# A change to a kernel

A Trainium2 kernel in raw Bass. Each change is traced through the code before it is run; then its result is given, and at the end why.

## The inputs

From the reference program:

~~~python
kernel_name = 'mk_macaron_d1_jaxref_r8_8ca1bd'
~~~

The reference program's inputs, by name, type and shape:

~~~text
L0_attn_x: float32 [4, 512, 256]
L0_attn_Wq: float32 [256, 2048]
L0_attn_Wk: float32 [256, 2048]
L0_attn_Wv: float32 [256, 2048]
L0_attn_phi_scale: float32 [16, 1, 128]
L0_attn_phi_bias: float32 [16, 1, 128]
L0_attn_Wo: float32 [2048, 256]
L0_attn_bo: float32 [256]
L0_ffn_ln1_w: float32 [256]
L0_ffn_ln2_w: float32 [256]
L0_ffn_wq: float32 [256, 2048]
L0_ffn_wk: float32 [256, 2048]
L0_ffn_wv: float32 [256, 2048]
L0_ffn_wo: float32 [2048, 256]
L0_ffn_gate_w: float32 [16, 256]
L0_ffn_eg_w: float32 [16, 176, 256]
L0_ffn_eu_w: float32 [16, 176, 256]
L0_ffn_ed_w: float32 [16, 256, 176]
L0_ffn_sg_w: float32 [352, 256]
L0_ffn_su_w: float32 [352, 256]
L0_ffn_sd_w: float32 [256, 352]
~~~

## The kernel

This version passes the check below. Parts that the changes do not touch are left out, as marked.

~~~python
from contextlib import ExitStack, contextmanager
import concourse.bass as bass
from concourse import mybir
F32 = mybir.dt.float32
F32R = mybir.dt.float32r
BF16 = mybir.dt.bfloat16
ALU = mybir.AluOpType
ACT = mybir.ActivationFunctionType
AX = mybir.AxisListType
P = 128
SEQS, SEQ, D = 4, 512, 256
TOKENS = SEQS * SEQ
TILES = TOKENS // P
TPS = SEQ // P
KT = D // P
HEADS, HD = 16, 128
GROUP = 4
GROUPS = HEADS // GROUP
GW = GROUP * HD
STEPS = SEQS * GROUP
# ... lines 21 to 28 left out
WIDTH = [P * (i + 1) for i in range(TPS)]
E_AT = [sum(WIDTH[:i]) for i in range(TPS)]
E_ALL = sum(WIDTH)
DOWN = list(range(TPS - 1, -1, -1))
@contextmanager
def phase_semaphores(nc):
    held = []
    def new_sem(name):
        held.append(nc.alloc_semaphore(name=name))
# ... lines 38 to 41 left out
def product(pe, out, a_hi, a_lo, b_hi, b_lo, first, last, shared_bank=False):
    pe.matmul(out, a_hi, b_hi, start=first, stop=False, skip_group_check=shared_bank)
    pe.matmul(out, a_hi, b_lo, start=False, stop=False, skip_group_check=shared_bank)
    return pe.matmul(out, a_lo, b_hi, start=False, stop=last, skip_group_check=shared_bank)
def norm_phase(nc, tag, src, ln_out, rms, weight, hT_hi, hT_lo, ident, loads=None, add_row=None):
    with ExitStack() as ctx:
# ... lines 48 to 50 left out
        def sem(name):
            return new_sem(f"{tag}_{name}")
# ... lines 53 to 58 left out
        BANKS = 4
        tp = ctx.enter_context(nc.psum_tensor(f"{tag}_tp", [P, BANKS, 512], F32))
# ... lines 61 to 66 left out
        normed = sem("normed")
# ... lines 68 to 80 left out
        def _(sp):
            for dst, src_dram in loads or []:
                sp.dma_start(dst, src_dram).then_inc(loaded, 16)
            if n_loads:
                sp.wait_ge(loaded, 16 * n_loads)
        @block.vector
        def _(dve):
            dve.sem_inc(split_done, BANKS)
            if n_loads:
                dve.wait_ge(loaded, 16 * n_loads)
            if ln:
# ... lines 92 to 97 left out
                dve.tensor_scalar(var, mv[:, :, 1], LN_EPS, None, ALU.add).then_inc(var_ready, 1)
# ... lines 99 to 101 left out
                for t in range(TILES):
                    dve.tensor_scalar(ln_dst[:, t, :], src[:, t, :], mv[:, t, 0:1], rstd[:, t:t + 1],
                                      ALU.subtract, ALU.mult).then_inc(normed, 1)
            if rms:
                dve.wait_ge(squared, TILES)
                dve.tensor_scalar(ms, squares[:, :], 1.0 / D, RMS_EPS, ALU.mult, ALU.add).then_inc(ms_ready, 1)
# ... lines 108 to 110 left out
            if add_row is not None:
                dve.wait_ge(normed, TILES)
                dve.tensor_tensor(src[:, :, :], src[:, :, :],
                                  add_row.unsqueeze(1).to_broadcast([P, TILES, D]), ALU.add).then_inc(rstd_ready, 1)
# ... lines 115 to 121 left out
            for b in range(SEQS):
                if rms and b + 1 < SEQS:
                    scaled(b + 1)
                for k in range(KT):
                    n = KT * b + k
                    dve.wait_ge(hi_done, n + 1)
                    bank = tp[:, n % BANKS, :]
                    at = slice(SEQ * b, SEQ * b + SEQ)
                    if weight is None:
                        dve.tensor_tensor(hT_lo[:, k, at], bank, hT_hi[:, k, at].bitcast(F32),
                                          ALU.subtract).then_inc(split_done, 1)
                    else:
                        dve.scalar_tensor_tensor(out=hT_lo[:, k, at], in0=bank, scalar=weight[:, k:k + 1],
                                                 in1=hT_hi[:, k, at].bitcast(F32), op0=ALU.mult,
                                                 op1=ALU.subtract).then_inc(split_done, 1)
        @block.scalar
        def _(act):
# ... lines 139 to 141 left out
            if rms:
                for t in range(TILES):
                    if ln:
                        act.wait_ge(normed, t + 1)
                    act.activation(z[:, t, :], (ln_out if ln else src)[:, t, :], ACT.Square,
                                   accum_out=squares[:, t:t + 1]).then_inc(squared, 1)
                act.wait_ge(ms_ready, 1)
                act.activation(rms_std, ms, ACT.Sqrt).then_inc(rms_std_ready, 1)
            for b in range(SEQS):
                for k in range(KT):
                    n = KT * b + k
                    act.wait_ge(turned, n + 1)
                    act.activation(hT_hi[:, k, SEQ * b:SEQ * b + SEQ], tp[:, n % BANKS, :], ACT.Copy,
                                   scale=1.0 if weight is None else weight[:, k:k + 1]).then_inc(hi_done, 1)
        @block.tensor
        def _(pe):
            for b in range(SEQS):
                if rms:
                    pe.wait_ge(z_ready, b + 1)
                else:
                    pe.wait_ge(normed, TPS * b + TPS)
                for k in range(KT):
                    n = KT * b + k
                    pe.wait_ge(split_done, n + 1)
                    for i in range(TPS):
                        last = pe.transpose(tp[:, n % BANKS, P * i:P * i + P],
                                            z[:, TPS * b + i, P * k:P * k + P], ident[:, :])
                    last.then_inc(turned, 1)
def projection_order():
    order = [("q", 0), ("k", 0)] + [("v", 0, t) for t in range(TPS)]
# ... lines 172 to 188 stand in the diff
    with ExitStack() as ctx:
        new_sem = ctx.enter_context(phase_semaphores(nc))
        def sb(name, shape, dt=F32):
            return ctx.enter_context(nc.sbuf_tensor(f"{tag}_{name}", shape, dt))
        def ps(name, banks):
            return ctx.enter_context(nc.psum_tensor(f"{tag}_{name}", [P, banks, 512], F32))
        def sem(name):
            return new_sem(f"{tag}_{name}")
        raw_qk = sb("raw_qk", [P, 2, 2, KT, HD])
        raw_vo = sb("raw_vo", [P, KT * GW])
        raw_v = raw_vo[:, :].rearrange("p (k n) -> p k n", k=KT)
        raw_o = raw_vo[:, :].rearrange("p (h d) -> p h d", h=GROUP)
        wqk_hi, wqk_lo = (sb(f"wqk_{s}", [P, 2, KT, GW], F32R) for s in ("hi", "lo"))
        wv_hi, wv_lo = (sb(f"wv_{s}", [P, KT, GW], F32R) for s in ("hi", "lo"))
        wo_hi, wo_lo = (sb(f"wo_{s}", [P, GROUP, D], F32R) for s in ("hi", "lo"))
        qk_hi, qk_lo = (sb(f"qk_{s}", [P, 2, 2, SEQ], F32R) for s in ("hi", "lo"))
        v_hi, v_lo = (sb(f"v_{s}", [P, 2, TPS, GW], F32R) for s in ("hi", "lo"))
        e = sb("e", [P, 2, E_ALL])
        pt_hi, pt_lo = (sb(f"pt_{s}", [P, E_ALL], F32R) for s in ("hi", "lo"))
        ao_hi, ao_lo = (sb(f"ao_{s}", [P, GROUP, SEQ], F32R) for s in ("hi", "lo"))
        nmax = sb("nmax", [P, 2, TPS])
        den = sb("den", [P, 2, 2, TPS])
        rden = sb("rden", [P, 2, 2, TPS])
        if linear:
            loc = sb("loc", [P, 2, TPS, P])
            phi_hi, phi_lo = (sb(f"phi_{s}", [P, 2, 2, SEQ], F32R) for s in ("hi", "lo"))
            phi_sc = sb("phi_sc", [P, 2, GROUP])
            exp_z = sb("exp_z", [P, 2, SEQ])
            relu_z = sb("relu_z", [P, 2, SEQ])
        proj_ps = ps("proj_ps", PROJ_BANKS)
# ... lines 219 to 225 stand in the diff
        proj_done = sem("proj_done")
        proj_hi = sem("proj_hi")
        proj_split = sem("proj_split")
        s_done = sem("s_done")
        max_done = sem("max_done")
        exp_done = sem("exp_done")
        rden_done = sem("rden_done")
        normed = sem("normed")
        t_done = sem("t_done")
        t_hi = sem("t_hi")
        t_split = sem("t_split")
# ... lines 237 to 244 stand in the diff
            local_done = sem("local_done")
            a_read = sem("a_read")
            phi_done = sem("phi_done")
            phi_step = sem("phi_step")
            pool_step = sem("pool_step")
        block = ctx.enter_context(nc.Block())
        @block.sync
        def _(sp):
            with sp.Fori(0, GROUPS) as g:
# ... lines 254 to 260 stand in the diff
                    if piece == "v":
                        sp.dma_start(raw_v, wv_dram[:, :, bass.ds(g * GW, GW)]).then_inc(done, 16)
                    elif piece == "o":
                        sp.dma_start(raw_o, wo_dram[:, bass.ds(g * GROUP, GROUP), :]).then_inc(done, 16)
                    else:
                        h = int(piece[2])
                        for j, w in enumerate((wq_dram, wk_dram)):
                            sp.dma_start(raw_qk[:, h % 2, j, :, :],
                                         w[:, :, bass.ds(g * GW + HD * h, HD)]).then_inc(done, 16)
        def piece_views(piece):
# ... lines 271 to 275 left out
            at = slice(HD * h, HD * h + HD)
            return [(raw_qk[:, h % 2, j, :, :], wqk_hi[:, j, :, at], wqk_lo[:, j, :, at]) for j in range(2)]
        @block.gpsimd
        def _(pool):
            pool.sem_inc(w_split, NP)
            def weights_lo(g, p):
                pool.wait_ge(w_hi_done, NP * g + p + 1)
                for raw, hi, lo in piece_views(PIECES[p]):
                    last = pool.tensor_tensor(lo, raw, hi.bitcast(F32), ALU.subtract)
                last.then_inc(w_split, 1)
            def normalise(g, n):
                buf = n % 2
                pool.wait_ge(rden_done, STEPS * g + n + 1)
                if linear:
                    pool.tensor_tensor(loc[:, buf, :, :], loc[:, buf, :, :],
                                       rden[:, buf, 0, :].unsqueeze(2).to_broadcast([P, TPS, P]),
                                       ALU.mult).then_inc(pool_step, 1)
                for i in DOWN:
                    w = e[:, buf, E_AT[i]:E_AT[i] + WIDTH[i]]
                    last = pool.tensor_tensor(w, w, rden[:, buf, int(linear), i:i + 1].to_broadcast([P, WIDTH[i]]),
                                              ALU.mult)
                    if linear:
                        last.then_inc(pool_step, 1)
                if linear:
                    pool.wait_ge(pool_step, (1 + TPS) * (STEPS * g + n + 1))
                    for i in DOWN:
                        w = e[:, buf, E_AT[i] + P * i:E_AT[i] + P * i + P]
                        last = pool.tensor_tensor(w, w, loc[:, buf, i, :], ALU.add)
                last.then_inc(normed, 1)
            with pool.Fori(0, GROUPS) as g:
                for p in range(3):
                    weights_lo(g, p)
                for n in range(STEPS):
                    if n < NP - 3:
                        weights_lo(g, 3 + n)
                    normalise(g, n)
# ... lines 312 to 323 stand in the diff
                    at = slice(SEQ * b + P * t, SEQ * b + P * t + P)
                    for k in range(KT):
                        last = product(pe, out, hT_hi[:, k, at], hT_lo[:, k, at], wv_hi[:, k, :], wv_lo[:, k, :],
                                       k == 0, k == KT - 1)
                else:
                    j, (b, h) = "qk".index(unit[0]), divmod(unit[1], GROUP)
                    if b == 0:
                        pe.wait_ge(w_split, NP + NP * g + PIECES.index(f"qk{h}") + 1)
                    cols, at = slice(HD * h, HD * h + HD), slice(SEQ * b, SEQ * b + SEQ)
                    for k in range(KT):
# ... lines 334 to 366 stand in the diff
                    at = slice(P * i, P * i + P)
# ... lines 368 to 445 stand in the diff
                piece = PIECES[p]
# ... lines 447 to 453 stand in the diff
                    act.wait_ge(proj_done, PROJS * g + PROJ_AT[("k", STEPS - GROUP + int(piece[2]))] + 1)
                for raw, hi, _ in piece_views(piece):
                    last = act.activation(hi, raw, ACT.Copy)
                last.then_inc(w_hi_done, 1)
            def project_hi(g, unit):
                u = PROJ_AT[unit]
                bank = proj_ps[:, u % PROJ_BANKS, :]
                act.wait_ge(proj_done, PROJS + PROJS * g + u + 1)
                if unit[0] == "v":
                    last = act.activation(v_hi[:, unit[1] % 2, unit[2], :], bank, ACT.Copy)
                else:
                    j, n = "qk".index(unit[0]), unit[1]
                    last = act.activation(qk_hi[:, j, n % 2, :], bank, ACT.Copy, scale=SCALE if j == 0 else 1.0)
                    if linear:
                        act.wait_ge(phi_done, 2 * (STEPS * g + n) + j + 1)
                        act.wait_ge(phi_loaded, 32 * (g + 1))
                        s, c = (phi_sc[:, i, n % GROUP:n % GROUP + 1] for i in range(2))
# ... lines 471 to 493 stand in the diff
            with act.Fori(0, GROUPS) as g:
                weights_hi(g, 0)
                weights_hi(g, 1)
                project_hi(g, ("q", 0))
                project_hi(g, ("k", 0))
                weights_hi(g, 2)
# ... lines 500 to 545 stand in the diff
                    return
                j, n = "qk".index(unit[0]), unit[1]
                at = (slice(None), j, n % 2, slice(None))
                if j == 0:
                    dve.scalar_tensor_tensor(out=qk_lo[at], in0=bank, scalar=SCALE, in1=qk_hi[at].bitcast(F32),
                                             op0=ALU.mult, op1=ALU.subtract).then_inc(proj_split, 1)
                else:
                    dve.tensor_tensor(qk_lo[at], bank, qk_hi[at].bitcast(F32), ALU.subtract).then_inc(proj_split, 1)
                if linear:
                    u = 2 * n + j
                    dve.scalar_tensor_tensor(out=relu_z[:, j, :], in0=exp_z[:, j, :], scalar=1.0, in1=relu_z[:, j, :],
                                             op0=ALU.min, op1=ALU.add).then_inc(phi_step, 1)
                    dve.wait_ge(phi_step, 4 * STEPS * g + 2 * u + 1)
                    dve.tensor_scalar(phi_hi[at], relu_z[:, j, :], 10.0, None, ALU.min).then_inc(phi_step, 1)
                    dve.wait_ge(phi_step, 4 * STEPS * g + 2 * u + 2)
# ... lines 561 to 655 stand in the diff
        new_sem = ctx.enter_context(phase_semaphores(nc))
        def sb(name, shape, dt=F32):
            return ctx.enter_context(nc.sbuf_tensor(f"{tag}_{name}", shape, dt))
        def sem(name):
            return new_sem(f"{tag}_{name}")
        gate = sb("gate", [P, KT, EXPERTS])
# ... lines 662 to 680 left out
        shifted_done, exp_done, cw_ready, turned, copied = (
            sem("shifted_done"), sem("exp_done"), sem("cw_ready"), sem("turned"), sem("copied"))
        block = ctx.enter_context(nc.Block())
        @block.sync
        def _(sp):
            sp.dma_start(gate[:, :, :], gate_dram).then_inc(loaded, 16)
        @block.tensor
        def _(pe):
            pe.wait_ge(split, 2)
            for t in range(TILES):
                for k in range(KT):
                    last = product(pe, logits[:, t, :], tT_hi[:, k, P * t:P * t + P], tT_lo[:, k, P * t:P * t + P],
# ... lines 693 to 695 left out
            for t in range(TILES):
                last = pe.transpose(cw_ps[0:CW_ROWS, t // 8, P * (t % 8):P * (t % 8) + P], cw3[:, t, :], ident_bf[:, :])
            last.then_inc(turned, 1)
        @block.scalar
        def _(act):
            act.wait_ge(shifted_done, 1)
            act.activation(ex[:, :, :], shifted[:, :, :], ACT.Exp).then_inc(exp_done, 1)
        @block.vector
        def _(dve):
# ... lines 705 to 709 left out
            dve.tensor_tensor(gate_lo[:, :, :], gate[:, :, :], gate_hi[:, :, :].bitcast(F32),
                              ALU.subtract).then_inc(split, 1)
# ... lines 712 to 717 left out
            dve.tensor_reduce(rowmax[:, :], logits[:, :, :], AX.X, ALU.max).then_inc(vec, 1)
            dve.wait_ge(vec, 2)
            dve.tensor_tensor(shifted[:, :, :], logits[:, :, :], spread(rowmax), ALU.subtract).then_inc(shifted_done, 1)
            dve.wait_ge(exp_done, 1)
            dve.tensor_reduce(rowsum[:, :], ex[:, :, :], AX.X, ALU.add).then_inc(vec, 1)
# ... lines 723 to 725 left out
            dve.tensor_tensor(probs[:, :, 0:EXPERTS], ex[:, :, :], spread(rsum), ALU.mult).then_inc(vec, 1)
# ... lines 727 to 738 left out
            dve.tensor_tensor(sel[:, :, :], probs[:, :, 0:EXPERTS], rest[:, :, 0:EXPERTS],
                              ALU.subtract).then_inc(vec, 1)
            dve.wait_ge(vec, 10)
            dve.tensor_reduce(topsum[:, :], sel[:, :, :], AX.X, ALU.add).then_inc(vec, 1)
# ... lines 743 to 745 left out
            dve.tensor_tensor(cw[:, :, :], sel[:, :, :], spread(rtop), ALU.mult).then_inc(vec, 1)
# ... lines 747 to 750 left out
            dve.tensor_tensor(left1[:, :, :], cw[:, :, :], parts[0], ALU.subtract).then_inc(vec, 1)
# ... lines 752 to 754 left out
            dve.tensor_tensor(left2[:, :, :], left1[:, :, :], parts[1], ALU.subtract).then_inc(vec, 1)
# ... lines 756 to 760 left out
def experts_phase(nc, tag, tT_hi, tT_lo, cwT, sel_dram, w_dram, y, x, out_dram):
    up_dram, down_dram = w_dram
    sel_words = sel_dram.bitcast(F32)
    with ExitStack() as ctx:
# ... lines 765 to 767 left out
        def ps(name, banks):
            return ctx.enter_context(nc.psum_tensor(f"{tag}_{name}", [P, banks, 512], F32))
        def sem(name):
            return new_sem(f"{tag}_{name}")
# ... lines 772 to 797 left out
        def _(sp):
            with sp.Fori(0, CHUNK_GROUPS) as g:
                for c in range(CPG):
                    sp.wait_ge(w_split, CPG * g + c + 1)
# ... lines 802 to 804 left out
                    sp.dma_start(raw_dn[:, c, :], down_dram[bass.ds(g * (CPG * P) + c * P, P), :]).then_inc(raw_loaded[c], 16)
                for c in range(CPG):
                    sp.wait_ge(dn_done, UNITS * g + CPG * (SEQS - 1) + c + 1)
                    sp.dma_start(sel_bf[:, c, :].bitcast(F32),
                                 sel_words[:, bass.ds(g * (CPG * P // 2) + c * P // 2, P // 2)]).then_inc(sel_loaded[c], 16)
            if out_dram is not None:
                for b in range(SEQS):
                    sp.wait_ge(x_added, b + 1)
                    sp.dma_start(out_dram[:, TPS * b:TPS * b + TPS, :],
                                 x[:, TPS * b:TPS * b + TPS, :]).then_inc(stored, 16)
                sp.wait_ge(stored, 16 * SEQS)
        @block.gpsimd
        def _(pool):
            pool.sem_inc(w_split, CPG)
            with pool.Fori(0, CHUNK_GROUPS) as g:
                for c in range(CPG):
                    pool.wait_ge(w_hi_done, CPG * g + c + 1)
                    pool.tensor_tensor(up_lo[:, c], raw_up[:, c], up_hi[:, c].bitcast(F32), ALU.subtract)
                    pool.tensor_tensor(dn_lo[:, c, :], raw_dn[:, c, :], dn_hi[:, c, :].bitcast(F32),
                                       ALU.subtract).then_inc(w_split, 1)
        @block.tensor
        def _(pe):
            pe.sem_inc(dn_done, UNITS)
            def up(g, k):
# ... lines 829 to 833 left out
                at = slice(SEQ * b, SEQ * b + SEQ)
# ... lines 835 to 838 left out
                pe.matmul(cw_ps[:, k % 2, :], sel_bf[:, c, :], cwT[:, at], start=True, stop=True).then_inc(up_done, 1)
            def down(g, k):
                b, c = divmod(k, CPG)
                pe.wait_ge(hh_split, UNITS * g + k + 1)
                if c == 0:
                    pe.wait_ge(y_added, 2 * SEQS * g + 2 * b + 2)
                for t in range(TPS):
                    at = slice(P * t, P * t + P)
# ... lines 847 to 857 left out
        def _(act):
            def weights_hi(g, c):
                act.wait_ge(raw_loaded[c], 48 * (g + 1))
                act.wait_ge(dn_done, UNITS * g + CPG * (SEQS - 1) + c + 1)
                act.activation(up_hi[:, c], raw_up[:, c], ACT.Copy)
                act.activation(dn_hi[:, c, :], raw_dn[:, c, :], ACT.Copy).then_inc(w_hi_done, 1)
            with act.Fori(0, CHUNK_GROUPS) as g:
                weights_hi(g, 0)
                for k in range(UNITS):
# ... lines 867 to 871 left out
                    act.activation(hh_hi[:, k % 2, :], hh[:, k % 2, :], ACT.Copy).then_inc(hh_hi_done, 1)
        @block.vector
        def _(dve):
            dve.sem_inc(gated, 2)
            dve.sem_inc(y_added, 2)
            def add_down(g, b, m):
                t = TPS * b + 2 * m
                dve.tensor_tensor(y[:, t:t + 2, :], dn_ps[:, m, :].rearrange("p (t d) -> p t d", d=D),
                                  y[:, t:t + 2, :], ALU.add).then_inc(y_added, 1)
# ... lines 881 to 897 left out
            for b in range(SEQS):
                at = slice(TPS * b, TPS * b + TPS)
                dve.scalar_tensor_tensor(out=x[:, at, :], in0=y[:, at, :], scalar=0.5, in1=x[:, at, :],
                                         op0=ALU.mult, op1=ALU.add).then_inc(x_added, 1)
def macaron_kernel(nc, x_in, Wq, Wk, Wv, phi_scale_in, phi_bias_in, Wo, bo_in, ln1_in, ln2_in, wq, wk, wv, wo,
                   gate_w, eg_w, eu_w, ed_w, ident_in, ident_bf_in, causal_in, local_in, block_mask_in, sel_in, out):
    with ExitStack() as ctx:
        def sb(name, shape, dt=F32):
            return ctx.enter_context(nc.sbuf_tensor(name, shape, dt))
        ident = sb("ident", [P, P])
        ident_bf = sb("ident_bf", [P, P], BF16)
        causal_bf = sb("causal_bf", [P, P], BF16)
# ... lines 910 to 934 left out
        with ExitStack() as inner:
# ... lines 936 to 938 left out
            block_mask = sbi("block_mask", [P, SEQ])
# ... lines 940 to 946 left out
def kernel(**inputs):
# ... lines 948 to 962 left out
    block_mask = np.ones((P, SEQ), np.float32)
# ... lines 964 to 986 left out
    args = [nc.dram_tensor(name, a.shape, mybir.dt.from_np(a.dtype), kind="ExternalInput").ap()
            for name, a in arrays.items()]
    args.append(nc.dram_tensor("out", (TOKENS, D), F32, kind="ExternalOutput").ap())
# ... lines 990 to 992 left out
~~~

## The check

Each version is built for the chip and then run in the instruction-level simulator with its race detector on. The run must end, and the outputs must be finite and agree with the reference within bounds. A version can fail by a data race, a semaphore race, a deadlock, NaN or inf, wrong values, a read of memory that it has not written, or a refusal by the build. The simulator fills memory that was never written with NaN and refuses most reads of bytes that still belong to an earlier tile.

## Change 1, to the kernel above

~~~diff
--- before.py
+++ after.py
@@ -172,17 +172,29 @@
     for n in range(STEPS):
         if n + 1 < STEPS:
             order += [("q", n + 1), ("k", n + 1)]
-        if n // GROUP + 1 < SEQS:
-            order.append(("v", n // GROUP + 1, n % GROUP))
-    return order
+        order += extra_units(n)
+    return order + [("o", SEQS - 1, m) for m in range(2)]
+def extra_units(n):
+    b, h = divmod(n, GROUP)
+    return ([("v", b + 1, h)] if b + 1 < SEQS else []) + ([("o", b - 1, m) for m in range(2)] if h == 1 and b else [])
 PROJ = projection_order()
 PROJ_AT = {unit: u for u, unit in enumerate(PROJ)}
 PROJS = len(PROJ)
+SPLIT = [unit for unit in PROJ if unit[0] != "o"]
+SPLIT_AT = {unit: u for u, unit in enumerate(SPLIT)}
+SPLITS = len(SPLIT)
 PIECES = ["qk0", "v", "qk1", "qk2", "qk3", "o"]
 NP = len(PIECES)
-PROJ_BANKS, S_BANKS, T_BANKS = 2, 2, 2
+PROJ_BANKS, S_BANKS, T_BANKS = 2, 2, 3
+S_UNITS = [[3], [2], [1, 0]]
+SU = len(S_UNITS)
+T_UNITS = [[0], [1], [2, 3]]
+TU = len(T_UNITS)
 PT_AT = [sum(SEQ - P * i for i in range(j)) for j in range(TPS)]
 LOADS = [("qk0", 4), ("qk1", 5), ("v", 6), ("qk2", NP + 1), ("qk3", NP + 3), ("o", NP + 2)]
+def turned_columns(tiles):
+    w = sum(SEQ - P * j for j in tiles)
+    return slice(PT_AT[tiles[0]], PT_AT[tiles[0]] + w), w
 def attention_phase(nc, tag, linear, hT_hi, hT_lo, acc, w_dram, consts):
     wq_dram, wk_dram, wv_dram, wo_dram = w_dram
     ident, ident_bf, causal_bf, local_bf, block_mask, phi_scale, phi_bias = consts
@@ -219,7 +231,6 @@
         s_ps = ps("s_ps", S_BANKS)
         t_ps = ps("t_ps", T_BANKS)
         pv_ps = ps("pv_ps", 1)
-        o_ps = ps("o_ps", 1)
         raw_loaded = [sem(f"raw_{p}") for p in PIECES]
         w_hi_done = sem("w_hi_done")
         w_split = sem("w_split")
@@ -237,8 +248,6 @@
         pv_done = sem("pv_done")
         ao_hi_done = sem("ao_hi_done")
         ao_split = sem("ao_split")
-        o_done = sem("o_done")
-        o_added = sem("o_added")
         dve_step = sem("dve_step")
         if linear:
             phi_loaded = sem("phi_loaded")
@@ -254,7 +263,7 @@
                 for piece, count in LOADS:
                     done = raw_loaded[PIECES.index(piece)]
                     if linear and piece == "qk2":
-                        sp.wait_ge(proj_hi, PROJS * g + PROJ_AT[("k", STEPS - 1)] + 1)
+                        sp.wait_ge(proj_hi, SPLITS * g + SPLIT_AT[("k", STEPS - 1)] + 1)
                         for j, a in enumerate((phi_scale, phi_bias)):
                             sp.dma_start(phi_sc[:, j, :], a[:, bass.ds(g * GROUP, GROUP)]).then_inc(phi_loaded, 16)
                     sp.wait_ge(w_split, NP * g + count)
@@ -312,12 +321,13 @@
         @block.tensor
         def _(pe):
             pe.sem_inc(proj_done, PROJS)
-            pe.sem_inc(o_done, 2 * SEQS)
             def project(g, unit):
                 u = PROJ_AT[unit]
                 out = proj_ps[:, u % PROJ_BANKS, :]
                 pe.wait_ge(proj_split, PROJS * g + u + 1)
-                if unit[0] == "v":
+                if unit[0] == "o":
+                    last = out_project(g, unit[1], unit[2], out)
+                elif unit[0] == "v":
                     _, b, t = unit
                     if unit == ("v", 0, 0):
                         pe.wait_ge(w_split, NP + NP * g + PIECES.index("v") + 1)
@@ -334,33 +344,34 @@
                         last = product(pe, out, wqk_hi[:, j, k, cols], wqk_lo[:, j, k, cols],
                                        hT_hi[:, k, at], hT_lo[:, k, at], k == 0, k == KT - 1)
                 last.then_inc(proj_done, 1)
-            def free_s_bank(g, n, slot):
+            def scores(g, n, unit):
+                buf = n % 2
+                bank = s_ps[:, (unit + (SU + 1) * n + 1 if linear else unit + SU * n) % S_BANKS, :]
                 if not linear:
-                    pe.wait_ge(exp_done, TPS * STEPS * g + TPS * n + slot + 1)
-                elif slot == 2:
+                    pe.wait_ge(exp_done, SU * (STEPS * g + n) + unit + 1)
+                elif S_UNITS[unit] == [2]:
                     pe.wait_ge(exp_done, STEPS * g + n + 1)
                 else:
-                    pe.wait_ge(a_read, TPS * STEPS * g + TPS * n + [3, 4, 0, 5, 6][slot])
-            def scores(g, n, i, slot):
-                buf = n % 2
-                units = (TPS + int(linear)) * n + slot
-                out = s_ps[:, units % S_BANKS, 0:WIDTH[i]]
-                free_s_bank(g, n, slot)
+                    pe.wait_ge(a_read, SU * (STEPS * g + n) + (SU if unit == 0 else SU + 1))
                 a_hi, a_lo = (phi_hi, phi_lo) if linear else (qk_hi, qk_lo)
                 if linear:
                     pe.wait_ge(phi_done, 2 + 2 * (STEPS * g + n) + 2)
                 else:
                     pe.wait_ge(proj_split, PROJ_BANKS + PROJS * g + PROJ_AT[("k", n)] + 1)
-                at = slice(P * i, P * i + P)
-                last = product(pe, out, a_hi[:, 0, buf, at], a_lo[:, 0, buf, at],
-                               a_hi[:, 1, buf, 0:WIDTH[i]], a_lo[:, 1, buf, 0:WIDTH[i]], True, linear)
-                if not linear:
-                    last = pe.matmul(out[:, P * i:P * i + P], ident_bf[:, :], causal_bf[:, :], start=False, stop=True)
+                start = 0
+                for i in S_UNITS[unit]:
+                    at, out = slice(P * i, P * i + P), bank[:, start:start + WIDTH[i]]
+                    last = product(pe, out, a_hi[:, 0, buf, at], a_lo[:, 0, buf, at],
+                                   a_hi[:, 1, buf, 0:WIDTH[i]], a_lo[:, 1, buf, 0:WIDTH[i]], True, linear)
+                    if not linear:
+                        last = pe.matmul(out[:, P * i:P * i + P], ident_bf[:, :], causal_bf[:, :],
+                                         start=False, stop=True)
+                    start += WIDTH[i]
                 last.then_inc(s_done, 1)
             def local_scores(g, n):
                 buf = n % 2
-                out = s_ps[:, (TPS + 1) * n % S_BANKS, :]
-                free_s_bank(g, n, 0)
+                out = s_ps[:, (SU + 1) * n % S_BANKS, :]
+                pe.wait_ge(a_read, SU * (STEPS * g + n) + SU - 1)
                 pe.wait_ge(proj_split, PROJ_BANKS + PROJS * g + PROJ_AT[("k", n)] + 1)
                 pe.matmul(out, ident_bf[:, :], local_bf[:, :], start=True, stop=False)
                 for i in range(TPS):
@@ -368,78 +379,66 @@
                     last = product(pe, out[:, at], qk_hi[:, 0, buf, at], qk_lo[:, 0, buf, at],
                                    qk_hi[:, 1, buf, at], qk_lo[:, 1, buf, at], False, i == TPS - 1)
                 last.then_inc(local_done, 1)
-            def turn(g, n, j):
-                if j == 0:
-                    pe.wait_ge(normed, STEPS * g + n + 1)
-                pe.wait_ge(t_split, TPS * (STEPS * g + n) + j + 1)
-                for i in range(j, TPS):
-                    last = pe.transpose(t_ps[:, j % T_BANKS, P * (i - j):P * (i - j) + P],
-                                        e[:, n % 2, E_AT[i] + P * j:E_AT[i] + P * j + P], ident[:, :])
-                last.then_inc(t_done, 1)
-            def times_v(g, n, j):
+            def turn(g, n):
+                pe.wait_ge(normed, STEPS * g + n + 1)
+                for unit, tiles in enumerate(T_UNITS):
+                    pe.wait_ge(t_split, TU * (STEPS * g + n) + unit + 1)
+                    for j in tiles:
+                        for i in range(j, TPS):
+                            start = PT_AT[j] - PT_AT[tiles[0]] + P * (i - j)
+                            last = pe.transpose(t_ps[:, unit, start:start + P],
+                                                e[:, n % 2, E_AT[i] + P * j:E_AT[i] + P * j + P], ident[:, :])
+                    last.then_inc(t_done, 1)
+            def times_v(g, n):
                 b, h = divmod(n, GROUP)
-                if j == 0:
-                    pe.wait_ge(ao_split, STEPS * g + n + 1)
-                    pe.wait_ge(proj_split, PROJ_BANKS + PROJS * g + PROJ_AT[("v", b, TPS - 1)] + 1)
-                pe.wait_ge(t_split, T_BANKS + TPS * (STEPS * g + n) + j + 1)
-                cols, w = slice(HD * h, HD * h + HD), SEQ - P * j
-                last = product(pe, pv_ps[:, 0, P * j:SEQ], v_hi[:, b % 2, j, cols], v_lo[:, b % 2, j, cols],
-                               pt_hi[:, PT_AT[j]:PT_AT[j] + w], pt_lo[:, PT_AT[j]:PT_AT[j] + w], j == 0, j == TPS - 1)
-                if j == TPS - 1:
-                    last.then_inc(pv_done, 1)
-            def out_project(g, b, m):
+                pe.wait_ge(ao_split, STEPS * g + n + 1)
+                pe.wait_ge(proj_split, PROJ_BANKS + PROJS * g + PROJ_AT[("v", b, TPS - 1)] + 1)
+                cols = slice(HD * h, HD * h + HD)
+                for unit, tiles in enumerate(T_UNITS):
+                    pe.wait_ge(t_split, T_BANKS + TU * (STEPS * g + n) + unit + 1)
+                    for j in tiles:
+                        at = slice(PT_AT[j], PT_AT[j] + SEQ - P * j)
+                        last = product(pe, pv_ps[:, 0, P * j:SEQ], v_hi[:, b % 2, j, cols], v_lo[:, b % 2, j, cols],
+                                       pt_hi[:, at], pt_lo[:, at], j == 0, j == TPS - 1)
+                last.then_inc(pv_done, 1)
+            def out_project(g, b, m, bank):
                 if b == 0 and m == 0:
                     pe.wait_ge(w_split, NP + NP * g + PIECES.index("o") + 1)
                 pe.wait_ge(ao_split, 1 + STEPS * g + GROUP * b + GROUP)
-                pe.wait_ge(o_added, 2 * SEQS * g + 2 * b + m + 1)
                 for half in range(2):
                     at = slice(P * (2 * m + half), P * (2 * m + half) + P)
                     for h in range(GROUP):
-                        last = product(pe, o_ps[:, 0, D * half:D * half + D], ao_hi[:, h, at], ao_lo[:, h, at],
+                        last = product(pe, bank[:, D * half:D * half + D], ao_hi[:, h, at], ao_lo[:, h, at],
                                        wo_hi[:, h, :], wo_lo[:, h, :], h == 0, h == GROUP - 1)
-                last.then_inc(o_done, 1)
+                return last
             with pe.Fori(0, GROUPS) as g:
                 for unit in PROJ[:2 + TPS]:
                     project(g, unit)
                 for n in range(STEPS + 1):
-                    now, before = n < STEPS, n >= 1
-                    o_turn = n % GROUP == 1 and n > GROUP
-                    if o_turn:
-                        out_project(g, n // GROUP - 1, 0)
-                    if now and linear:
-                        local_scores(g, n)
-                    if now:
-                        scores(g, n, 3, int(linear))
+                    if n < STEPS:
+                        if linear:
+                            local_scores(g, n)
+                        else:
+                            scores(g, n, 0)
                     if n + 1 < STEPS:
                         project(g, ("q", n + 1))
-                    if now:
-                        scores(g, n, 2, 1 + int(linear))
-                    if o_turn:
-                        out_project(g, n // GROUP - 1, 1)
+                    if n < STEPS:
+                        for unit in range(int(not linear), SU):
+                            scores(g, n, unit)
+                    if n >= 1:
+                        turn(g, n - 1)
                     if n + 1 < STEPS:
                         project(g, ("k", n + 1))
-                    if before:
-                        turn(g, n - 1, 0)
-                    if now:
-                        scores(g, n, 1, 2 + int(linear))
-                    if before:
-                        turn(g, n - 1, 1)
-                        times_v(g, n - 1, 0)
-                    if now:
-                        scores(g, n, 0, 3 + int(linear))
-                    if before:
-                        turn(g, n - 1, 2)
-                        times_v(g, n - 1, 1)
-                        turn(g, n - 1, 3)
-                        times_v(g, n - 1, 2)
-                        times_v(g, n - 1, 3)
-                    if n // GROUP + 1 < SEQS:
-                        project(g, ("v", n // GROUP + 1, n % GROUP))
+                    if n < STEPS:
+                        for unit in extra_units(n):
+                            project(g, unit)
+                    if n >= 1:
+                        times_v(g, n - 1)
                 for m in range(2):
-                    out_project(g, SEQS - 1, m)
+                    project(g, ("o", SEQS - 1, m))
         @block.scalar
         def _(act):
-            act.sem_inc(proj_hi, PROJS)
+            act.sem_inc(proj_hi, SPLITS)
             if not linear:
                 act.sem_inc(exp_done, S_BANKS)
             def weights_hi(g, p):
@@ -447,7 +446,7 @@
                 n_dma = 1 if piece in "vo" else 2
                 act.wait_ge(raw_loaded[p], 16 * n_dma * (g + 1))
                 if piece == "o":
-                    act.wait_ge(o_done, 2 * SEQS * g + 2 * SEQS)
+                    act.wait_ge(proj_done, PROJS * g + PROJ_AT[("o", SEQS - 1, 1)] + 1)
                 elif piece == "v":
                     act.wait_ge(proj_done, PROJS * g + PROJ_AT[("v", SEQS - 1, TPS - 1)] + 1)
                 else:
@@ -471,23 +470,27 @@
                         act.activation(exp_z[:, j, :], bank, ACT.Exp, bias=c, scale=s)
                         last = act.activation(relu_z[:, j, :], bank, ACT.Relu, bias=c, scale=s)
                 last.then_inc(proj_hi, 1)
-            def exponent(g, n, i, slot):
-                buf = n % 2
-                act.wait_ge(max_done, TPS * (STEPS * g + n) + slot + 1)
-                act.activation(e[:, buf, E_AT[i]:E_AT[i] + WIDTH[i]], s_ps[:, (TPS * n + slot) % S_BANKS, 0:WIDTH[i]],
-                               ACT.Exp, bias=nmax[:, buf, i:i + 1],
-                               accum_out=den[:, buf, 0, i:i + 1]).then_inc(exp_done, 1)
+            def exponents(g, n, unit):
+                buf, start = n % 2, 0
+                for i in S_UNITS[unit]:
+                    act.wait_ge(max_done, TPS * (STEPS * g + n) + DOWN.index(i) + 1)
+                    last = act.activation(e[:, buf, E_AT[i]:E_AT[i] + WIDTH[i]],
+                                          s_ps[:, (SU * n + unit) % S_BANKS, start:start + WIDTH[i]],
+                                          ACT.Exp, bias=nmax[:, buf, i:i + 1], accum_out=den[:, buf, 0, i:i + 1])
+                    start += WIDTH[i]
+                last.then_inc(exp_done, 1)
             def local_exponents(g, n):
                 buf = n % 2
                 act.wait_ge(max_done, STEPS * g + n + 1)
                 for i in range(TPS):
-                    last = act.activation(loc[:, buf, i, :], s_ps[:, (TPS + 1) * n % S_BANKS, P * i:P * i + P],
+                    last = act.activation(loc[:, buf, i, :], s_ps[:, (SU + 1) * n % S_BANKS, P * i:P * i + P],
                                           ACT.Exp, bias=nmax[:, buf, i:i + 1], accum_out=den[:, buf, 0, i:i + 1])
                 last.then_inc(exp_done, 1)
-            def turned_hi(g, n, j):
-                act.wait_ge(t_done, TPS * (STEPS * g + n) + j + 1)
-                w = SEQ - P * j
-                act.activation(pt_hi[:, PT_AT[j]:PT_AT[j] + w], t_ps[:, j % T_BANKS, 0:w], ACT.Copy).then_inc(t_hi, 1)
+            def turned_hi(g, n):
+                for unit, tiles in enumerate(T_UNITS):
+                    act.wait_ge(t_done, TU * (STEPS * g + n) + unit + 1)
+                    at, w = turned_columns(tiles)
+                    act.activation(pt_hi[:, at], t_ps[:, unit, 0:w], ACT.Copy).then_inc(t_hi, 1)
             def out_hi(g, n):
                 act.wait_ge(pv_done, STEPS * g + n + 1)
                 act.activation(ao_hi[:, n % GROUP, :], pv_ps[:, 0, :], ACT.Copy).then_inc(ao_hi_done, 1)
@@ -500,46 +503,46 @@
                 for t in range(TPS):
                     project_hi(g, ("v", 0, t))
                 for n in range(STEPS + 1):
-                    now, before = n < STEPS, n >= 1
                     if n < NP - 3:
                         weights_hi(g, 3 + n)
-                    if now and linear:
-                        local_exponents(g, n)
-                    if now and not linear:
-                        exponent(g, n, 3, 0)
+                    if n < STEPS:
+                        if linear:
+                            local_exponents(g, n)
+                        else:
+                            exponents(g, n, 0)
                     if n + 1 < STEPS:
                         project_hi(g, ("q", n + 1))
-                    if now and not linear:
-                        exponent(g, n, 2, 1)
+                    if n < STEPS and not linear:
+                        for unit in range(1, SU):
+                            exponents(g, n, unit)
+                    if n >= 1:
+                        turned_hi(g, n - 1)
                     if n + 1 < STEPS:
                         project_hi(g, ("k", n + 1))
-                    if before:
-                        turned_hi(g, n - 1, 0)
-                    if now and not linear:
-                        exponent(g, n, 1, 2)
-                    if before:
-                        turned_hi(g, n - 1, 1)
-                    if now and not linear:
-                        exponent(g, n, 0, 3)
-                    if before:
-                        turned_hi(g, n - 1, 2)
-                        turned_hi(g, n - 1, 3)
+                    if n < STEPS:
+                        for unit in extra_units(n):
+                            if unit[0] == "v":
+                                project_hi(g, unit)
+                    if n >= 1:
                         out_hi(g, n - 1)
-                    if n // GROUP + 1 < SEQS:
-                        project_hi(g, ("v", n // GROUP + 1, n % GROUP))
         @block.vector
         def _(dve):
             dve.sem_inc(proj_split, PROJ_BANKS)
             dve.sem_inc(t_split, T_BANKS)
             dve.sem_inc(ao_split, 1)
-            dve.sem_inc(o_added, 1)
             if linear:
-                dve.sem_inc(a_read, TPS)
+                dve.sem_inc(a_read, SU)
                 dve.sem_inc(phi_done, 2)
             def project_lo(g, unit):
                 u = PROJ_AT[unit]
                 bank = proj_ps[:, u % PROJ_BANKS, :]
-                dve.wait_ge(proj_hi, PROJS + PROJS * g + u + 1)
+                if unit[0] == "o":
+                    dve.wait_ge(proj_done, PROJS + PROJS * g + u + 1)
+                    t = TPS * unit[1] + 2 * unit[2]
+                    dve.tensor_tensor(acc[:, t:t + 2, :], bank.rearrange("p (t d) -> p t d", d=D),
+                                      acc[:, t:t + 2, :], ALU.add).then_inc(proj_split, 1)
+                    return
+                dve.wait_ge(proj_hi, SPLITS + SPLITS * g + SPLIT_AT[unit] + 1)
                 if unit[0] == "v":
                     at = (slice(None), unit[1] % 2, unit[2], slice(None))
                     dve.tensor_tensor(v_lo[at], bank, v_hi[at].bitcast(F32), ALU.subtract).then_inc(proj_split, 1)
@@ -561,95 +564,82 @@
                     dve.scalar_tensor_tensor(out=phi_lo[at], in0=relu_z[:, j, :], scalar=10.0,
                                              in1=phi_hi[at].bitcast(F32), op0=ALU.min,
                                              op1=ALU.subtract).then_inc(phi_done, 1)
-            def row_max(g, n, i, slot):
-                dve.wait_ge(s_done, TPS * (STEPS * g + n) + slot + 1)
-                dve.tensor_reduce(nmax[:, n % 2, i:i + 1], s_ps[:, (TPS * n + slot) % S_BANKS, 0:WIDTH[i]],
-                                  AX.X, ALU.max, negate=True).then_inc(max_done, 1)
+            def row_max(g, n, unit):
+                dve.wait_ge(s_done, SU * (STEPS * g + n) + unit + 1)
+                start = 0
+                for i in S_UNITS[unit]:
+                    dve.tensor_reduce(nmax[:, n % 2, i:i + 1],
+                                      s_ps[:, (SU * n + unit) % S_BANKS, start:start + WIDTH[i]],
+                                      AX.X, ALU.max, negate=True).then_inc(max_done, 1)
+                    start += WIDTH[i]
             def local_max(g, n):
                 dve.wait_ge(local_done, STEPS * g + n + 1)
                 dve.tensor_reduce(nmax[:, n % 2, :],
-                                  s_ps[:, (TPS + 1) * n % S_BANKS, :].rearrange("p (i k) -> p i k", k=P),
+                                  s_ps[:, (SU + 1) * n % S_BANKS, :].rearrange("p (i k) -> p i k", k=P),
                                   AX.X, ALU.max, negate=True).then_inc(max_done, 1)
-            def linear_weights(g, n, i, slot):
-                dve.wait_ge(s_done, TPS * (STEPS * g + n) + slot)
-                dve.tensor_tensor_reduce(e[:, n % 2, E_AT[i]:E_AT[i] + WIDTH[i]],
-                                         s_ps[:, ((TPS + 1) * n + slot) % S_BANKS, 0:WIDTH[i]],
-                                         block_mask[:, SEQ - WIDTH[i]:SEQ], 1.0, 0.0, ALU.mult, ALU.add,
-                                         den[:, n % 2, 1, i:i + 1]).then_inc(a_read, 1)
+            def linear_weights(g, n, unit):
+                dve.wait_ge(s_done, SU * (STEPS * g + n) + unit + 1)
+                start = 0
+                for i in S_UNITS[unit]:
+                    last = dve.tensor_tensor_reduce(e[:, n % 2, E_AT[i]:E_AT[i] + WIDTH[i]],
+                                                    s_ps[:, ((SU + 1) * n + 1 + unit) % S_BANKS, start:start + WIDTH[i]],
+                                                    block_mask[:, SEQ - WIDTH[i]:SEQ], 1.0, 0.0, ALU.mult, ALU.add,
+                                                    den[:, n % 2, 1, i:i + 1])
+                    start += WIDTH[i]
+                last.then_inc(a_read, 1)
             def invert(g, n):
                 buf = n % 2
                 if linear:
                     dve.wait_ge(exp_done, STEPS * g + n + 1)
-                    dve.wait_ge(a_read, TPS + TPS * (STEPS * g + n + 1))
+                    dve.wait_ge(a_read, SU + SU * (STEPS * g + n + 1))
                     dve.tensor_scalar(den[:, buf, :, :], den[:, buf, :, :], DEN_EPS, None,
                                       ALU.max).then_inc(dve_step, 1)
                     dve.wait_ge(dve_step, STEPS * g + n + 1)
                     dve.reciprocal(rden[:, buf, :, :], den[:, buf, :, :]).then_inc(rden_done, 1)
                 else:
-                    dve.wait_ge(exp_done, S_BANKS + TPS * (STEPS * g + n + 1))
+                    dve.wait_ge(exp_done, S_BANKS + SU * (STEPS * g + n + 1))
                     dve.reciprocal(rden[:, buf, 0, :], den[:, buf, 0, :]).then_inc(rden_done, 1)
-            def turned_lo(g, n, j):
-                dve.wait_ge(t_hi, TPS * (STEPS * g + n) + j + 1)
-                w = SEQ - P * j
-                at = slice(PT_AT[j], PT_AT[j] + w)
-                dve.tensor_tensor(pt_lo[:, at], t_ps[:, j % T_BANKS, 0:w], pt_hi[:, at].bitcast(F32),
-                                  ALU.subtract).then_inc(t_split, 1)
+            def turned_lo(g, n):
+                for unit, tiles in enumerate(T_UNITS):
+                    dve.wait_ge(t_hi, TU * (STEPS * g + n) + unit + 1)
+                    at, w = turned_columns(tiles)
+                    dve.tensor_tensor(pt_lo[:, at], t_ps[:, unit, 0:w], pt_hi[:, at].bitcast(F32),
+                                      ALU.subtract).then_inc(t_split, 1)
             def out_lo(g, n):
                 dve.wait_ge(ao_hi_done, STEPS * g + n + 1)
                 h = n % GROUP
                 dve.tensor_tensor(ao_lo[:, h, :], pv_ps[:, 0, :], ao_hi[:, h, :].bitcast(F32),
                                   ALU.subtract).then_inc(ao_split, 1)
-            def add_out(g, b, m):
-                dve.wait_ge(o_done, 2 * SEQS + 2 * SEQS * g + 2 * b + m + 1)
-                t = TPS * b + 2 * m
-                dve.tensor_tensor(acc[:, t:t + 2, :], o_ps[:, 0, :].rearrange("p (t d) -> p t d", d=D),
-                                  acc[:, t:t + 2, :], ALU.add).then_inc(o_added, 1)
             with dve.Fori(0, GROUPS) as g:
                 for unit in PROJ[:2 + TPS]:
                     project_lo(g, unit)
                 for n in range(STEPS + 1):
-                    now, before = n < STEPS, n >= 1
-                    o_turn = n % GROUP == 1 and n > GROUP
-                    if o_turn:
-                        add_out(g, n // GROUP - 1, 0)
-                    if now and linear:
-                        local_max(g, n)
-                        linear_weights(g, n, 3, 1)
-                    elif now:
-                        row_max(g, n, 3, 0)
+                    if n < STEPS:
+                        if linear:
+                            local_max(g, n)
+                        else:
+                            row_max(g, n, 0)
                     if n + 1 < STEPS:
                         project_lo(g, ("q", n + 1))
-                    if now and linear:
-                        linear_weights(g, n, 2, 2)
-                    elif now:
-                        row_max(g, n, 2, 1)
-                    if o_turn:
-                        add_out(g, n // GROUP - 1, 1)
+                    if n < STEPS:
+                        for unit in range(int(not linear), SU):
+                            if linear:
+                                linear_weights(g, n, unit)
+                            else:
+                                row_max(g, n, unit)
+                    if n >= 1:
+                        turned_lo(g, n - 1)
+                    if n < STEPS:
+                        invert(g, n)
                     if n + 1 < STEPS:
                         project_lo(g, ("k", n + 1))
-                    if before:
-                        turned_lo(g, n - 1, 0)
-                    if now and linear:
-                        linear_weights(g, n, 1, 3)
-                    elif now:
-                        row_max(g, n, 1, 2)
-                    if before:
-                        turned_lo(g, n - 1, 1)
-                    if now and linear:
-                        linear_weights(g, n, 0, 4)
-                    elif now:
-                        row_max(g, n, 0, 3)
-                    if before:
-                        turned_lo(g, n - 1, 2)
-                    if now:
-                        invert(g, n)
-                    if before:
-                        turned_lo(g, n - 1, 3)
+                    if n < STEPS:
+                        for unit in extra_units(n):
+                            project_lo(g, unit)
+                    if n >= 1:
                         out_lo(g, n - 1)
-                    if n // GROUP + 1 < SEQS:
-                        project_lo(g, ("v", n // GROUP + 1, n % GROUP))
                 for m in range(2):
-                    add_out(g, SEQS - 1, m)
+                    project_lo(g, ("o", SEQS - 1, m))
 def routing_phase(nc, tag, tT_hi, tT_lo, gate_dram, ident_bf, cwT):
     E1 = EXPERTS + 1
     with ExitStack() as ctx:
~~~

### Trace

1. Hunks in order.
 - `extra_units(n)` puts `v` and `o` units in `PROJ`. New `SPLIT`, `S_UNITS=[[3],[2],[1,0]]`, `T_UNITS=[[0],[1],[2,3]]`, `T_BANKS=3`.
 - `o_ps`, `o_done`, `o_added` go. Output projection uses `proj_ps`.
 - SP waits `proj_hi` by `SPLITS`.
 - PE: `scores`, `local_scores`, `turn`, `times_v` work in units. The step order changes, with extras before `times_v`.
 - ACT: `exponents`, `turned_hi`, extras before `out_hi`; `weights_hi("o")` waits `proj_done`.
 - DVE: `project_lo` handles `o`; `row_max`, `linear_weights`, `turned_lo` per unit; new order.

2. Does PSUM fit? `proj_ps` 2, `s_ps` 2, `t_ps` 3, `pv_ps` 1 make 8 banks; before it was 2+2+2+1+1, also 8. Fits. The unit `[1,0]` is 256+128 = 384 columns, and `[2,3]` is 256+128 = 384, both within 512.

3. Do the projection counters agree? `PROJ` is q0, k0, v(0,0..3), then per n q(n+1), k(n+1), `extra_units(n)`, and last o(3,0), o(3,1). PE, and DVE in `project_lo`, walk the same order; for n=5 the extras are v(2,1), o(0,0), o(0,1). PE waits `proj_split >= PROJS*g + u + 1` with a start of 2, so unit u waits for the release of u-2. ACT walks only the non-`o` units, and `proj_hi` starts at `SPLITS` and is awaited by `SPLIT_AT`. For `o`, DVE waits `proj_done >= PROJS + PROJS*g + u + 1` and increments `proj_split`. These agree. The removed `o_done` waits are replaced: `weights_hi` waits for `PROJ_AT[("o", SEQS - 1, 1)] + 1` over the initial `PROJS`, which is the previous group's last `o`.

4. Are the linear score banks protected? `local_scores` uses bank 0, and units 0, 1, 2 use 1, 0, 1. At n=0 unit 0 waits `a_read >= 3`, met by the initial 3. Unit 1 waits `exp_done >= 1`, the local exponents. Unit 2 waits `a_read >= 4`, unit 0 read. At n=1 local waits `a_read >= 5`, which is 3+2, unit 1 of n=0; unit 0 waits 6, all of n=0. Correct.

5. Non-linear banks: the running unit index U=3n+unit waits `exp_done >= U+1`, and the start is 2, so U-2 must be done. `exp_done` comes from `last`, the final activation of a unit, and ACT is strict FIFO. Within unit 2 the second `start=True` clears bits of the bank, not data (the Trainium skill's PSUM page), after the i=1 group has been closed by its causal matmul, so both column ranges hold.

6. But do ACT and DVE meet in that bank? Unit 2 of n=0 has index 2, bank 0. DVE runs `tensor_reduce` for i=1 on columns 0:256, incrementing `max_done` to 3, and then at once `tensor_reduce` for i=0 on columns 256:384. ACT in `exponents` waits `max_done >= TPS*0 + DOWN.index(1) + 1` = 3, and starts reading columns 0:256 of bank 0. Nothing makes ACT wait for the i=0 reduction, whose increment makes 4. The Trainium skill's PSUM page states that two engines on one bank and quadrant collide, reads against reads and disjoint columns included. This is a bank conflict in the non-linear phase. Whether the detector reports read against read is not settled by the code, so other memory is followed too.

7. Transposes: `t_split` starts at 3; turn of step m, unit u waits 3m+u+1, which is `turned_lo` of step m-1, unit u. `times_v` waits 3+3m+u+1. `pt_hi` of step m is written after `t_done` of turn(m), which PE issues after times_v(m-1), and matmuls complete in order. Closed. For `[2,3]`, j=3 starts at 1152-896 = 256, matching `turned_columns`, 896 to 1280.

8. Does `ao` survive for `o`? o(b) is issued at n=4b+5 in the extras, ahead of times_v(4b+4). `out_hi(4b+4)`, which overwrites `ao_hi[:, 0]`, waits `pv_done` of that later product. The new order therefore protects `ao_hi`, and `ao_lo` follows `ao_hi_done`. o(3) comes after the loop, when `out_lo(15)` has run. No fault here.

9. Does the same move protect `v_hi`? The old code projected the `v` unit after the last `times_v` of the step; now `project(g, unit)` for extras precedes `times_v(g, n - 1)`. Take n=4. `extra_units(4)`: b=1, h=0, giving v(2,0). ACT writes `v_hi[:, unit[1] % 2, unit[2], :]` = `v_hi[:, 0, 0, :]`, and DVE writes `v_lo` of the same slot. PE's next call is times_v(3): `b, h = divmod(3, 4)` = (0, 3), reading `v_hi[:, 0, j, cols]` for j=0..3, with j=0 the same bytes. Those bytes should still be sequence 0's tile.

10. Does any wait hold ACT back? `project_hi` for v waits `proj_done >= PROJS + PROJS*g + u + 1`, satisfied by PE's v(2,0) product, which is issued before times_v(3). ACT then writes without waiting for `pv_done`; `out_hi(3)` with that wait comes after. DVE's `project_lo` waits only `proj_hi`. On PE, times_v(3) waits `ao_split`, `proj_split` up to v(0,3), and `t_split`; none orders the read before the overwrite, nor after it. The write and the read are unordered. The value read may be sequence 2's V, wrong for head 3 of sequence 0.

11. Other trips: n=8 writes v(3,0) into slot 1 while times_v(7), b=1, reads slot 1. At n=0 v(1,0) goes to slot 1, and no `times_v` of this group is pending; at n=5, v(2,1) meets times_v(4), b=1, slot 1, harmless. At n=12 no v is produced. So the fault is at n=4 and n=8, in linear and non-linear phases alike.

12. Does a deadlock come first? Iteration n: PE's turn(n-1) waits `normed`, fed by `invert(n-1)` of the previous DVE step. `invert(n)` needs `exp_done` of step n, which ACT gives before `turned_hi`. `project k` needs a release that DVE gives in its previous step or, at n=0, ahead of the steps. No cycle.

13. Weighing: the counters, banks and `ao` close. The `v_hi`/`v_lo` overwrite at n=4 is unordered on every schedule, and the shared score bank of step 6 is a second conflict of the same kind, met earlier in the non-linear phase. Wrong values could follow, but the race detector should meet the unordered accesses first. The forecast is a data race.

Verdict before the run: it fails with a data race (chance of passing: 4 in 100).

### Result

The version failed with a data race.

~~~text
PsumBankConflict: PSUM bank conflict (core 0): Activation READ(f1at_s_ps) and the earlier DVE READ(f1at_s_ps) both use PSUM bank 2, partitions 0-31, and nothing orders them: the earlier instruction is DVE instruction #87 and engine Activation is only synchronized with DVE instructions through #86.
Prior Instruction I-3192 : DVE TensorReduce out=[dt.float32@f1at_nmax_set:[[8, 128], [1, 1]]] in=[dt.float32@f1at_s_ps_set+256:[[1024, 128], [1, 128]]] op=AluOpType.max axis=AxisListType.X negate=True  update:S[f1at_max_done]++1
Current Instruction I-2396 : ACT Activation wait:S[f1at_max_done]>=R[Activation_tmp_2393] out=[dt.float32@f1at_e_set+128:[[2560, 128], [1, 256]], dt.float32@f1at_den_set+1:[[16, 128], [1, 1]]] in=[dt.float32@f1at_s_ps_set:[[1024, 128], [1, 256]], dt.float32@f1at_nmax_set+1:[[8, 128], [1, 1]], 1, 0] func=ActivationFunctionType.Exp 
~~~

## Trying a fix

Step 6 found it: #87 is the i=0 reduction on columns 256:384, while Activation, having waited only through #86, reads columns 0:256. `exponents` must first wait for the unit's last maximum. The separate overwrite of steps 9 and 10 needs `pv_done` in `project_hi`.

~~~diff
--- before.py
+++ after.py
@@ -460,4 +460,6 @@
                 act.wait_ge(proj_done, PROJS + PROJS * g + u + 1)
                 if unit[0] == "v":
+                    if unit[1] > 1:
+                        act.wait_ge(pv_done, STEPS * g + GROUP * (unit[1] - 1))
                     last = act.activation(v_hi[:, unit[1] % 2, unit[2], :], bank, ACT.Copy)
                 else:
@@ -473,6 +475,6 @@
             def exponents(g, n, unit):
                 buf, start = n % 2, 0
+                act.wait_ge(max_done, TPS * (STEPS * g + n) + DOWN.index(S_UNITS[unit][-1]) + 1)
                 for i in S_UNITS[unit]:
-                    act.wait_ge(max_done, TPS * (STEPS * g + n) + DOWN.index(i) + 1)
                     last = act.activation(e[:, buf, E_AT[i]:E_AT[i] + WIDTH[i]],
                                           s_ps[:, (SU * n + unit) % S_BANKS, start:start + WIDTH[i]],
~~~

Unit [1, 0] now waits for count 4, after both reductions. For v(2,0) the `pv_done` target is 4, so times_v(3) has finished; v(3,0) waits for 8. DVE follows through `proj_hi`. The new risk is a deadlock, but times_v(n - 1) waits for no extra unit of its own step, since `turned_lo` and the older `out_lo` come earlier. Earlier v units are covered by PE order. A further hidden fault in a left-out part remains possible. Chance of passing: 86 in 100.

The patched version passed the check.

The run confirms that both waits together pass the check; it tested neither alone, and the patched version was not run on a chip. The patch cures both conflicts. It gives up the overlap of tile 1's exponential with tile 0's maximum, and holds v(2,0) and v(3,0) until times_v(3) and times_v(7) end. For the later `v` units of sequences 2 and 3 the `pv_done` wait adds nothing beyond PE order.

## Why change 1 failed

The deciding rule is on the Trainium skill's PSUM page: two engines on one bank and quadrant at the same time conflict, reads and disjoint columns included. The old kernel gave each tile its own bank turn, so the tile's wait covered the bank's only reduction.

A run on a chip would be harmed whenever the reads overlap: the PSUM page measured ScalarE-read with VectorE-read as `PSUM_COLLISION`, mostly with wrong data.

The trace in hindsight. The forecast of a data race was right. Step 6 decided it, and the message settles its doubt: read against read is reported.

The second fault, of steps 9 to 11, recounts correctly: at n = 4 nothing orders the write of v(2,0) to slot 0 against the read by times_v(3), and at n = 8 the same holds for v(3,0) and times_v(7). The failing run stopped before it, so that race was not shown by a run. The patched version orders the pair through `pv_done` and leaves the PE order alone, which still protects `ao_hi` for the `o` units. No step rested on left-out lines.

To carry over. When tiles that had separate PSUM banks are packed into one, check that any two accesses by different engines to one bank and quadrant are ordered, in either direction, reads and other tiles' columns included.
